# A change to a kernel

A Trainium2 kernel in raw Bass. Each change is traced through the code before it is run; then its result is given, and at the end why.

## The inputs

From the reference program:

~~~python
kernel_name = 'mk_decoder_preln_d2_seqx_r4_838b66'
~~~

The reference program's inputs, by name, type and shape:

~~~text
x: float32 [16, 256, 256]
ctx_768: float32 [16, 120, 192]
L0_attn_in_proj_w: float32 [768, 256]
L0_attn_out_proj_w: float32 [256, 256]
L0_attn_ln_gamma: float32 [256]
L0_attn_ln_beta: float32 [256]
L0_xattn_wq: float32 [256, 256]
L0_xattn_bq: float32 [256]
L0_xattn_wk: float32 [256, 192]
L0_xattn_bk: float32 [256]
L0_xattn_wv: float32 [256, 192]
L0_xattn_bv: float32 [256]
L0_xattn_wo: float32 [256, 256]
L0_xattn_bo: float32 [256]
L0_ffn_kernel: float32 [256, 256]
L0_ffn_bias: float32 [256]
L0_ffn_a: float32 [256, 16]
L0_ffn_b: float32 [16, 256]
L1_attn_q_w: float32 [256, 256]
L1_attn_q_b: float32 [256]
L1_attn_k_w: float32 [256, 256]
L1_attn_k_b: float32 [256]
L1_attn_v_w: float32 [256, 256]
L1_attn_v_b: float32 [256]
L1_attn_o_w: float32 [256, 256]
L1_attn_o_b: float32 [256]
L1_attn_qn_scale: float32 [256]
L1_attn_kn_scale: float32 [256]
L1_xattn_Wq: float32 [256, 256]
L1_xattn_bq: float32 [256]
L1_xattn_Wk: float32 [192, 256]
L1_xattn_bk: float32 [256]
L1_xattn_Wv: float32 [192, 256]
L1_xattn_bv: float32 [256]
L1_ffn_expert_weights: float32 [64, 256, 256]
L1_ffn_hyperplanes: float32 [256, 6]
~~~

## The kernel

This version passes the check below. Parts that the changes do not touch are left out, as marked.

~~~python
from contextlib import ExitStack
import numpy as np
import concourse.bass as bass
from concourse import mybir
ALU = mybir.AluOpType
ACT = mybir.ActivationFunctionType
F32 = mybir.dt.float32
BF16 = mybir.dt.bfloat16
I32 = mybir.dt.int32
AX_X = mybir.AxisListType.X
P = 128
B = 16
S = 256
D = 256
H = 16
HD = D // H
TT = S // P
KT = D // P
SC = 120
C = 192
HH = P // HD
BF_PARTS = 3
PAIRS = [(0, 0), (0, 1), (1, 0), (0, 2), (2, 0), (1, 1)]
STACK = len(PAIRS) * HD
STACK_M = STACK + BF_PARTS
# ... lines 26 to 30 left out
CHUNKS = B * TT
# ... lines 32 to 43 left out
def over_batches(eng, step):
    step(-1, 1, False, True)
    step(0, 0, True, True)
    with eng.Fori(0, B // 2 - 1) as i:
        step(2 * i + 1, 1, True, True)
# ... lines 49 to 65 stand in the diff
    def __init__(self, nc):
        self.nc, self.held = nc, []
    def __enter__(self):
        return self
# ... lines 70 to 72 left out
    def __exit__(self, *_):
        self.nc.clear_and_free_semaphores(self.held)
        self.nc.all_engine_barrier()
def known(n, *values):
    return isinstance(n, int) and n in values
# ... lines 78 to 92 left out
def norm_factors(pool, own_sem, t, second_eps, factors_ok):
# ... lines 94 to 108 left out
    i.then_inc(factors_ok, 1)
def normalise_rows(dve, t, z, n, which=0):
    for tt in range(TT):
        i = dve.tensor_scalar(z[:, tt * D:(tt + 1) * D], t["x"][:, tile_at(n, tt)],
                              t["mv"][:, bass.ds(n * (TT * 2) + tt * 2, 1)], t["factors"][:, which, bass.ds(n * TT + tt, 1)],
                              ALU.subtract, ALU.mult)
    return i
def setup_stage(nc, t, d):
    with ExitStack() as ctx:
        stage_sems = ctx.enter_context(StageSemaphores(nc))
        sem = lambda name: stage_sems.new(name)
        sb = lambda name, shape, dt: ctx.enter_context(nc.sbuf_tensor(name, shape, dt))
        raw = sb("raw", [P, len(W_NAMES), 2, D], F32)
        st = sb("st", [P, CHUNKS, 6], F32)
        rows = sb("rows", [1, 5, D], F32)
# ... lines 124 to 161 left out
        def _(sp):
            for j, name in enumerate(W_NAMES):
                src = w_src[name]
                sp.dma_start(raw[:, j, :, 0:src.shape[1]], src.rearrange("(t p) f -> p t f", p=P)).then_inc(w_in, 16)
            sp.dma_start(ffn_w[:, :, :], d["ffn_w"].rearrange("(t p) f -> p t f", p=P)).then_inc(small_in, 16)
            sp.dma_start(lora_a[:, :, :], d["ffn_a"].rearrange("(t p) f -> p t f", p=P)).then_inc(small_in, 16)
            sp.dma_start(lora_b[:, :], d["ffn_b"]).then_inc(small_in, 16)
            sp.dma_start(t["hyper"][:, :, :], d["hyper"].rearrange("(t p) f -> p t f", p=P)).then_inc(small_in, 16)
            sp.dma_start(t["c_wq"][:, :, :], d["c_wq"].rearrange("(t p) f -> p t f", p=P)).then_inc(small_in, 16)
            for name in ("c_wk", "c_wv"):
                sp.dma_start(t[name][:, 0, :], d[name][0:P, :]).then_inc(small_in, 16)
                sp.dma_start(t[name][0:C - P, 1, :], d[name][P:C, :]).then_inc(small_in, 16)
            sp.dma_start(t["cos"][:, :], d["cos"]).then_inc(small_in, 16)
            sp.dma_start(t["sin"][:, :], d["sin"]).then_inc(small_in, 16)
# ... lines 176 to 183 left out
        def _(act):
# ... lines 185 to 198 left out
        def _(pool):
# ... lines 200 to 209 left out
        def _(dve):
# ... lines 211 to 282 left out
        def _(pe):
# ... lines 284 to 320 left out
def attention_stage(nc, t, d, kind):
    cross, sigmoid = kind == "cross", kind == "sigmoid"
    SK = SC if cross else S
    KC = 1 if cross else TT
    KP = SC if cross else P
    NC = 4 * KC
# ... lines 327 to 331 left out
    with ExitStack() as ctx:
        pre = kind + "_"
        stage_sems = ctx.enter_context(StageSemaphores(nc))
        sem = lambda name: stage_sems.new(pre + name)
        sb = lambda name, shape, dt: ctx.enter_context(nc.sbuf_tensor(pre + name, shape, dt))
        st = sb("st", [P, TT, 8], F32)
        z = sb("z", [P, TT * D], F32)
        zT = sb("zT", [P, KT, S], F32)
# ... lines 340 to 346 left out
        qstack, kstack, v = t["qstack"], t["kstack"], t["v"]
        if cross:
            cx = sb("cx", [SC, C], F32)
            cxT = sb("cxT", [P, 2, SC], F32)
# ... lines 351 to 356 left out
        else:
# ... lines 358 to 360 left out
            nT = sb("nT", [BF_PARTS * H, S], BF16)
        pre_bank = [ctx.enter_context(nc.psum_tensor(f"{pre}bank{i}", [P, 512], F32)) for i in range(2)]
        sT = [ctx.enter_context(nc.psum_tensor(f"{pre}sT{i}", [P, 4 * S], F32)) for i in range(2)]
        od = [ctx.enter_context(nc.psum_tensor(f"{pre}od{i}", [P, 2, S], F32)) for i in range(2)]
        factors_ok, pool_own = sem("factors_ok"), sem("pool_own")
        z_ok = sem("z_ok")
# ... lines 367 to 370 left out
        zT_ps, zT_ok = sem("zT_ps"), sem("zT_ok")
        proj_ps = {"q": sem("q_ps"), "k": sem("k_ps")}
# ... lines 373 to 377 left out
        v_ps, v_ok = sem("v_ps"), sem("v_ok")
        sT_ps, p_ok = sem("sT_ps"), sem("p_ok")
        pv_ps, attn_ok = sem("pv_ps"), sem("attn_ok")
        out_ps, res_ok, bo_ok = sem("out_ps"), sem("res_ok"), sem("bo_ok")
        cx_dma, cx_ps, cx_ok = (sem("cx_dma"), sem("cx_ps"), sem("cx_ok")) if cross else (None,) * 3
        s_ps, max_ok, n_ok = (sem("s_ps"), sem("max_ok"), sem("n_ok")) if not sigmoid else (None,) * 3
        nT_ps, nT_ok, n_dma = (sem("nT_ps"), sem("nT_ok"), sem("n_dma")) if not sigmoid else (None,) * 3
        tok_ok, rot_ok, tokq_ps, tokk_ps = (
            (sem("tok_ok"), sem("rot_ok"), sem("tokq_ps"), sem("tokk_ps")) if sigmoid else (None,) * 4)
# ... lines 387 to 392 left out
        if not sigmoid:
            jobs.update({("s", i): (1, max_ok, NS, i + 1) for i in range(NS)})
            jobs.update(nT=(1, nT_ok, 1, 1))
        order = list(jobs)
        def bank(job):
            return pre_bank[order.index(job) % 2]
        def bank_free(pe, job, n):
            mine = order.index(job)
# ... lines 401 to 407 stand in the diff
            half, par = c // KC // 2, c // KC % 2
            return half, par, [(g, 8 * half + 2 * g + par, ((2 * g + par) * KT + half)) for g in range(4)]
        block = ctx.enter_context(nc.Block())
        @block.sync
# ... lines 412 to 418 stand in the diff
                        sp.wait_ge(cx_ps, l)
                        alone(sp, passed)
                    sp.dma_start(cx[:, :], d["ctx"][bass.ds(l, 1), :, :].rearrange("b s c -> (b s) c")
                                 ).then_inc(cx_dma, 16)
                if not do_m:
                    return
                if sigmoid and not known(m, 0):
                    sp.wait_ge(sT_ps, n * NC + 1)
                    alone(sp, passed)
# ... lines 428 to 449 stand in the diff
                    own[0] += 1
                    i.then_inc(rope_own, 1)
                    pool.wait_ge(rope_own, l * 4 + own[0])
                if do_n and kind != "self":
                    pool.wait_ge(z_ok, n + 1)
                    bias = t["bc_x_o" if cross else "bc_l_o"]
                    for tt in range(TT):
                        x_t = t["x"][:, tile_at(n, tt)]
                        i = pool.tensor_tensor(x_t, x_t, bias[:, :], ALU.add)
                    i.then_inc(bo_ok, 1)
                if not do_l:
                    return
                if sigmoid:
                    for j, which in enumerate("qk"):
                        pool.wait_ge(tok_ok, 2 * l + j + 1)
                        if not known(l, 0):
                            pool.wait_ge(proj_ps[which], l)
                        pair = lambda a: a[:, :].rearrange("p (x two h) -> p x two h", two=2, h=HH)
                        link(pool.tensor_tensor(tok_cos[j][:, :], tok[j][:, :], t["cos"][:, :], ALU.mult))
                        pool.tensor_tensor(pair(tok_sin[j])[:, :, 0], pair(tok[j])[:, :, 1], pair(t["sin"])[:, :, 0], ALU.mult)
                        link(pool.tensor_tensor(pair(tok_sin[j])[:, :, 1], pair(tok[j])[:, :, 0], pair(t["sin"])[:, :, 1], ALU.mult))
                        i = pool.tensor_tensor(tok_rot[j][:, :], tok_cos[j][:, :], tok_sin[j][:, :], ALU.add)
                        i.then_inc(rot_ok, 1)
                for which in "qk":
                    pool.wait_ge(second_ok[which], l + 1)
                    p3 = parts[which][parity]
                    pool.tensor_tensor(p3[2][:, :], rest[which][:, :], p3[1][:, :], ALU.subtract).then_inc(parts_ok[which], 1)
            over_batches_ahead(pool, step)
        @block.scalar
        def _(act):
# ... lines 480 to 486 left out
            def transposed_rows(l):
                act.wait_ge(zT_ps, l + 1)
                if not known(l, 0):
                    act.wait_ge(v_ps, l)
                act.activation(zT[:, :, :].rearrange("p k s -> p (k s)"), bank("z")[:, :], ACT.Identity).then_inc(zT_ok, 1)
            def transposed_context(l):
                act.wait_ge(cx_ps, l + 1)
                if not known(l, 0):
                    act.wait_ge(v_ps, l)
                act.activation(cxT[:, 0, :], bank("cx")[:, 0:SC], ACT.Identity)
                act.activation(cxT[0:C - P, 1, :], bank("cx")[0:C - P, SC:2 * SC], ACT.Identity).then_inc(cx_ok, 1)
            def first_part(l, parity, which):
                act.wait_ge(proj_ps[which], l + 1)
                if not known(l, 0, 1):
                    act.wait_ge(stack_dma[which], (l - 1) * STACKED)
                w = width[which]
                dst = parts[which][parity][0]
                if sigmoid:
                    i = act.activation(dst[:, :], bank(which)[:, 0:KT * w], ACT.Identity)
                else:
                    col = t[("col_x_b" if cross else "col_in_") + which]
                    for j in range(KT):
                        i = act.activation(dst[:, j * w:(j + 1) * w], bank(which)[:, j * w:(j + 1) * w], ACT.Identity,
                                           bias=col[:, j:j + 1])
                i.then_inc(first_ok[which], 1)
# ... lines 512 to 538 stand in the diff
                            transposed_rows(l)
                        elif job == "cx":
                            transposed_context(l)
                        elif job.endswith("first"):
                            first_part(l, parity, job[0])
                        else:
                            second_part(l, parity, job[0])
            over_batches_ahead(act, step)
        @block.vector
        def _(dve):
            passed = sem("dve_passed")
            def rows(l):
                if known(l, 0):
                    dve.wait_ge(factors_ok, 1)
                else:
                    dve.wait_ge(zT_ps, l)
                normalise_rows(dve, t, z, l, 2 if kind == "self" else 0).then_inc(z_ok, 1)
# ... lines 556 to 560 left out
                    i = dve.scalar_tensor_tensor(tok[j][:, tt * D:(tt + 1) * D], bank("tokq" if j == 0 else "tokk")[:, tt * D:(tt + 1) * D],
                                                 t["factors"][:, 1, bass.ds(l * TT + tt, 1)],
                                                 t["bc_l_q" if j == 0 else "bc_l_k"][:, :], ALU.mult, ALU.add)
                i.then_inc(tok_ok, 1)
            def values(m, parity):
                dve.wait_ge(v_ps, m + 1)
                if not known(m, 0, 1):
                    dve.wait_ge(pv_ps, (m - 1) * NC)
                bias = t["bc_x_v" if cross else "bc_l_v" if sigmoid else "bc_in_v"]
                for k in range(KC):
                    src = bank("v")[0:KP, k * D:(k + 1) * D].rearrange("p (x two c) -> p x two c", two=2, c=HD)
                    b = bias[0:KP, :].rearrange("p (x two c) -> p x two c", two=2, c=HD)
                    for par in range(2):
                        dst = v[parity][0:KP, k, :, par * 48:par * 48 + HD]
                        i = dve.tensor_tensor(dst, src[:, :, par, :], b[:, :, par, :], ALU.add)
                i.then_inc(v_ok, 1)
            def left_over(l, parity, which):
                dve.wait_ge(first_ok[which], l + 1)
                if not known(l, 0):
                    dve.wait_ge(parts_ok[which], l)
                w = width[which]
                first = parts[which][parity][0]
# ... lines 583 to 589 left out
                i.then_inc(rest_ok[which], 1)
            def maxima(m, i):
                dve.wait_ge(s_ps, m * NS + i + 1)
# ... lines 593 to 608 left out
            def normalise(n, half):
# ... lines 610 to 615 left out
                dve.wait_ge(pv_ps, n * NC + (half + 1) * NC // 2)
                if not known(n, 0):
                    dve.wait_ge(out_ps, n)
# ... lines 619 to 624 left out
            def residual(n):
                dve.wait_ge(out_ps, n + 1)
# ... lines 627 to 629 left out
                dve.tensor_tensor(x_n, od[0][:, :, :].rearrange("p a s -> p (a s)"), x_n, ALU.add).then_inc(res_ok, 1)
            def stats(n):
                own = [0]
                def link(i):
                    own[0] += 1
                    i.then_inc(stats_own, 1)
                    dve.wait_ge(stats_own, n * 3 + own[0])
# ... lines 637 to 646 stand in the diff
                    values(m, 1 - parity)
                if do_l and sigmoid:
                    token_major(l, 0)
                    token_major(l, 1)
# ... lines 651 to 656 stand in the diff
                    for i in range(NS // 2):
                        maxima(m, i)
                if do_n:
                    normalise(n, 0)
                if do_l and sigmoid:
                    left_over(l, parity, "q")
                    left_over(l, parity, "k")
                if do_m and not sigmoid:
                    for i in range(NS // 2, NS):
                        maxima(m, i)
                    max_parts(m)
                if do_n:
                    normalise(n, 1)
            over_batches_ahead(dve, step)
        @block.tensor
        def _(pe):
            passed = sem("pe_passed")
            ident = t["ident"]
            def prepare(job, n, parity):
                m, l = n + 1, n + 2
                if job == "z":
                    pe.wait_ge(z_ok, l + 1)
# ... lines 679 to 683 left out
                    i.then_inc(zT_ps, 1)
                elif job == "cx":
# ... lines 686 to 688 left out
                    pe.transpose(bank("cx")[0:C - P, SC:2 * SC], cx[:, P:C], ident[0:SC, 0:SC]).then_inc(cx_ps, 1)
# ... lines 690 to 698 left out
                elif job in ("q", "k"):
                    w, wd = WQ if job == "q" else WK, width[job]
                    pe.wait_ge(zT_ok, l + 1)
                    if cross and job == "k":
                        pe.wait_ge(cx_ok, l + 1)
# ... lines 704 to 710 left out
                elif job in ("tokq", "tokk", "v"):
                    w = {"tokq": WQ, "tokk": WK, "v": WV}[job]
                    pe.wait_ge(cx_ok if cross else zT_ok, (m if job == "v" else l) + 1)
# ... lines 714 to 719 left out
                    i.then_inc({"tokq": tokq_ps, "tokk": tokk_ps, "v": v_ps}[job], 1)
# ... lines 721 to 728 left out
                else:
# ... lines 730 to 739 left out
                    i.then_inc(s_ps, 1)
            def scores(n, c, parity):
                if not (known(n, 0) and c < 2):
                    pe.wait_ge(p_ok, n * NC + c - 1)
# ... lines 744 to 749 left out
            def times_values(n, c, parity):
# ... lines 751 to 753 left out
                pe.wait_ge(p_ok, n * NC + c + 1)
                kt = c % KC
                first = c % (NC // 2) == 0
# ... lines 757 to 763 left out
            def project(n):
                pe.wait_ge(attn_ok, TT * (n + 1))
                for tt in range(TT):
                    for k in range(KT):
                        i = pe.matmul(od[0][:, tt, :], attnT[:, k, tt * P:(tt + 1) * P], t["wT"][:, WO, k, :],
                                      start=(k == 0), stop=(k == KT - 1))
                i.then_inc(out_ps, 1)
# ... lines 771 to 792 stand in the diff
                    pe.wait_ge(v_ok, n + 1)
                    if not sigmoid:
                        pe.wait_ge(n_dma, 16 * (n + 1))
                for c in range(NC + 1):
                    if do_n and c < NC:
# ... lines 798 to 807 stand in the diff
        stage_sems = ctx.enter_context(StageSemaphores(nc))
        sem = lambda name: stage_sems.new("ffn_" + name)
        sb = lambda name, shape, dt: ctx.enter_context(nc.sbuf_tensor("ffn_" + name, shape, dt))
        st = sb("st", [P, TT, 8], F32)
        z = [sb(f"z{i}", [P, TT * D], F32) for i in range(2)]
        zT = [sb(f"zT{i}", [P, KT * S], F32) for i in range(2)]
        zT_bank = [ctx.enter_context(nc.psum_tensor(f"ffn_zT_bank{i}", [P, 512], F32)) for i in range(2)]
        out_bank = [ctx.enter_context(nc.psum_tensor(f"ffn_out_bank{i}", [P, 512], F32)) for i in range(2)]
        factors_ok, pool_own, z_ok, zT_ps, zT_ok, out_ps, res_ok, bo_ok, dve_own = map(
            sem, ("factors_ok", "pool_own", "z_ok", "zT_ps", "zT_ok", "out_ps", "res_ok", "bo_ok", "dve_own"))
        block = ctx.enter_context(nc.Block())
# ... lines 819 to 838 stand in the diff
                    i = dve.tensor_tensor(x_n, out_bank[parity][:, :], x_n, ALU.add)
# ... lines 840 to 846 stand in the diff
            norm_factors(pool, pool_own, t, None, factors_ok)
            def step(n, parity, main, pre):
                if main:
                    pool.wait_ge(z_ok, n + 1)
                    for tt in range(TT):
                        x_t = t["x"][:, tile_at(n, tt)]
                        i = pool.tensor_tensor(x_t, x_t, t["bc_ffn"][:, :], ALU.add)
                    i.then_inc(bo_ok, 1)
            over_batches(pool, step)
        @block.scalar
        def _(act):
            def step(n, parity, main, pre):
                m = n + 1
                if pre:
                    act.wait_ge(zT_ps, m + 1)
                    if not known(m, 0, 1):
                        act.wait_ge(out_ps, m - 1)
                    act.activation(zT[1 - parity][:, :], zT_bank[1 - parity][:, :], ACT.Identity).then_inc(zT_ok, 1)
            over_batches(act, step)
        @block.tensor
        def _(pe):
            passed = sem("pe_passed")
            def step(n, parity, main, pre):
                m = n + 1
                if pre:
                    pe.wait_ge(z_ok, m + 1)
                    if not known(m, 0, 1):
                        pe.wait_ge(zT_ok, m - 1)
                    for k in range(KT):
                        for tt in range(TT):
                            i = pe.transpose(zT_bank[1 - parity][:, k * S + tt * P:k * S + (tt + 1) * P],
                                             z[1 - parity][:, tt * D + k * P:tt * D + (k + 1) * P], t["ident"][:, :])
                    i.then_inc(zT_ps, 1)
                if main:
                    pe.wait_ge(zT_ok, n + 1)
                    if not known(n, 0, 1):
                        pe.wait_ge(res_ok, n - 1)
                    for tt in range(TT):
                        for k in range(KT):
                            i = pe.matmul(out_bank[parity][:, tt * D:(tt + 1) * D],
                                          zT[parity][:, k * S + tt * P:k * S + (tt + 1) * P], t["ffn"][:, k, :],
                                          start=(k == 0), stop=(k == KT - 1))
                    i.then_inc(out_ps, 1)
            over_batches(pe, step)
def single_head_stage(nc, t, d):
    SCALE = D ** -0.5
    with ExitStack() as ctx:
        stage_sems = ctx.enter_context(StageSemaphores(nc))
        sem = lambda name: stage_sems.new("one_" + name)
        sb = lambda name, shape, dt: ctx.enter_context(nc.sbuf_tensor("one_" + name, shape, dt))
        st = sb("st", [P, TT, 8], F32)
        z = sb("z", [P, TT * D], F32)
        zT = sb("zT", [P, KT, S], F32)
        cx = sb("cx", [SC, C], F32)
        cxT = sb("cxT", [P, 2, SC], F32)
# ... lines 902 to 910 left out
        pre_bank = [ctx.enter_context(nc.psum_tensor(f"one_pre{i}", [P, 512], F32)) for i in range(2)]
        s_bank = ctx.enter_context(nc.psum_tensor("one_s_bank", [P, 512], F32))
        pT_bank = ctx.enter_context(nc.psum_tensor("one_pT_bank", [P, 512], F32))
        out_bank = ctx.enter_context(nc.psum_tensor("one_out_bank", [P, 512], F32))
        factors_ok, pool_own = map(sem, ("factors_ok", "pool_own"))
        (z_ok, dve_own, main_own, zT_ps, zT_ok, cx_dma, cx_ps, cx_ok, q_ps, q_ok, k_ps, k_ok, v_ps, v_ok, s_ps,
         max_ok, exp_ok, pT_ps, pT_ok, out_ps, res_ok) = map(sem, (
# ... lines 918 to 921 left out
        def _(sp):
            passed = sem("sp_passed")
            def step(n, parity, main, pre):
                m = n + 1
                if pre:
                    if main:
                        sp.wait_ge(cx_ps, m)
                        alone(sp, passed)
                    sp.dma_start(cx[:, :], d["ctx"][bass.ds(m, 1), :, :].rearrange("b s c -> (b s) c")
                                 ).then_inc(cx_dma, 16)
            over_batches(sp, step)
        @block.gpsimd
        def _(pool):
            norm_factors(pool, pool_own, t, None, factors_ok)
# ... lines 936 to 967 stand in the diff
                    dve.wait_ge(out_ps, n + 1)
                    for tt in range(TT):
                        x_t = t["x"][:, tile_at(n, tt)]
                        i = dve.scalar_tensor_tensor(x_t, out_bank[:, tt * D:(tt + 1) * D], rden[:, tt:tt + 1], x_t,
                                                     ALU.mult, ALU.add)
# ... lines 973 to 983 stand in the diff
                        act.wait_ge(pT_ps, n)
                        act.wait_ge(res_ok, n)
                    for tt in range(TT):
                        i = act.activation(probs[:, tt, :], s_bank[:, tt * SC:(tt + 1) * SC], ACT.Exp,
# ... lines 988 to 1002 stand in the diff
                    for j in range(KT):
                        i = act.activation(qT[1 - parity][:, j, :], pre_bank[0][:, j * S:(j + 1) * S], ACT.Identity,
                                           bias=t["col_c_bq"][:, j:j + 1])
                    i.then_inc(q_ok, 1)
                    act.wait_ge(k_ps, m + 1)
                    for j in range(KT):
                        i = act.activation(kT[1 - parity][:, j, :], pre_bank[1][:, j * SC:(j + 1) * SC], ACT.Identity,
                                           bias=t["col_c_bk"][:, j:j + 1])
                    i.then_inc(k_ok, 1)
                if main:
                    act.wait_ge(pT_ps, n + 1)
                    if not known(n, 0):
                        act.wait_ge(out_ps, n)
                    act.activation(pT[:, :], pT_bank[0:SC, 0:S], ACT.Identity).then_inc(pT_ok, 1)
            over_batches(act, step)
        @block.tensor
        def _(pe):
            passed = sem("pe_passed")
            ident = t["ident"]
            def step(n, parity, main, pre):
                m, par = n + 1, 1 - parity
                if main:
# ... lines 1025 to 1032 left out
                    i.then_inc(s_ps, 1)
                if pre:
                    pe.wait_ge(z_ok, m + 1)
# ... lines 1036 to 1041 left out
                    i.then_inc(zT_ps, 1)
# ... lines 1043 to 1046 left out
                    pe.transpose(pre_bank[1][0:C - P, SC:2 * SC], cx[:, P:C], ident[0:SC, 0:SC]).then_inc(cx_ps, 1)
                    pe.wait_ge(zT_ok, m + 1)
# ... lines 1049 to 1052 left out
                    i.then_inc(q_ps, 1)
                    pe.wait_ge(cx_ok, m + 1)
# ... lines 1055 to 1063 left out
                    i.then_inc(v_ps, 1)
                if main:
# ... lines 1066 to 1078 left out
                    i.then_inc(out_ps, 1)
            over_batches(pe, step)
def expert_stage(nc, t, d):
    RING = 4
    with ExitStack() as ctx:
        stage_sems = ctx.enter_context(StageSemaphores(nc))
        sem = lambda name: stage_sems.new("moe_" + name)
        sb = lambda name, shape, dt: ctx.enter_context(nc.sbuf_tensor("moe_" + name, shape, dt))
        st = sb("st", [P, TT, 8], F32)
        z = [sb(f"z{i}", [P, TT * D], F32) for i in range(2)]
        zT_all = sb("zT_all", [P, B * KT * S], F32)
        zT = [sb(f"zT{i}", [P, KT, P], F32) for i in range(RING)]
        col_sums = sb("col_sums", [P, B * KT * TT], F32)
        emb = sb("emb", [P, KT, B, TT], F32)
        work = sb("work", [CHUNKS, 8, NB], F32)
        one = sb("one", [CHUNKS, 8], F32)
# ... lines 1095 to 1100 stand in the diff
        factors_ok, pool_own = map(sem, ("factors_ok", "pool_own"))
        (z_ok, dve_own, zT_ps, zT_ok, sum_ok, emb_ok, hash_ps, hash_own, picked_ok, picked_dma, w_dma0, w_dma1, w_dma2,
         w_dma3, zcopy_ok, out_ps, res_ok, store) = map(sem, (
# ... lines 1104 to 1109 stand in the diff
                step(0, slot, slot)
            with eng.Fori(1, CHUNKS // RING) as i:
                for slot in range(RING):
                    step(i, i * RING + slot, slot)
        @block.sync
        def _(sp):
            sp.wait_ge(picked_ok, 1)
            sp.dma_start(picked_row[:, :], picked[:, :]).then_inc(picked_dma, 16)
            sp.wait_ge(picked_dma, 16)
            def step(i, c, slot):
# ... lines 1120 to 1126 stand in the diff
            over_chunks(sp, step)
        @block.gpsimd
        def _(pool):
            passed = sem("pool_passed")
            norm_factors(pool, pool_own, t, None, factors_ok)
            pool.wait_ge(zT_ok, B)
            def step(i, c, slot):
                if not known(i, 0):
                    pool.wait_ge(out_ps, c - RING + 1)
                base = i * (RING // TT * KT * S) + (slot // TT) * (KT * S) + (slot % TT) * P
                alone(pool, passed)
                for k in range(KT):
                    j = pool.tensor_copy(zT[slot][:, k, :], zT_all[:, bass.ds(base + k * S, P)])
                j.then_inc(zcopy_ok, 1)
            over_chunks(pool, step)
        @block.vector
        def _(dve):
            passed = sem("dve_passed")
            def step(n, parity, main, pre):
                m = n + 1
                if pre:
                    if known(m, 0):
                        dve.wait_ge(factors_ok, 1)
                    if not known(m, 0, 1):
                        dve.wait_ge(zT_ps, m - 1)
                    normalise_rows(dve, t, z[1 - parity], m).then_inc(z_ok, 1)
                if main:
                    dve.wait_ge(zT_ok, n + 1)
                    dve.tensor_reduce(col_sums[:, bass.ds(n * (KT * TT), KT * TT)],
                                      zT_all[:, bass.ds(n * (KT * S), KT * S)].rearrange("p (x s) -> p x s", s=P),
                                      AX_X, ALU.add).then_inc(sum_ok, 1)
# ... lines 1158 to 1163 left out
            dve.wait_ge(sum_ok, B)
# ... lines 1165 to 1182 left out
            link(dve.tensor_tensor(cand, tie, powers, ALU.add))
# ... lines 1184 to 1186 left out
            link(dve.tensor_reduce(one[:, 3:4], flipped, AX_X, ALU.add))
            link(dve.tensor_tensor(one[:, 4:5], one[:, 0:1], one[:, 2:3], ALU.add))
            link(dve.tensor_scalar(one[:, 5:6], one[:, 3:4], -2.0, None, ALU.mult))
            link(dve.tensor_tensor(one[:, 6:7], one[:, 4:5], one[:, 5:6], ALU.add))
# ... lines 1191 to 1200 stand in the diff
                m = n + 1
                if pre:
                    act.wait_ge(zT_ps, m + 1)
                    act.activation(zT_all[:, bass.ds(m * (KT * S), KT * S)], zT_bank[1 - parity][:, :],
                                   ACT.Identity).then_inc(zT_ok, 1)
            over_batches(act, step)
            def chunk(i, c, slot):
# ... lines 1208 to 1212 left out
            act.wait_ge(store, 16 * CHUNKS)
        @block.tensor
        def _(pe):
            passed = sem("pe_passed")
            def step(n, parity, main, pre):
                m = n + 1
                if pre:
                    pe.wait_ge(z_ok, m + 1)
                    if not known(m, 0, 1):
                        pe.wait_ge(zT_ok, m - 1)
                    for k in range(KT):
                        for tt in range(TT):
                            i = pe.transpose(zT_bank[1 - parity][:, k * S + tt * P:k * S + (tt + 1) * P],
                                             z[1 - parity][:, tt * D + k * P:tt * D + (k + 1) * P], t["ident"][:, :])
                    i.then_inc(zT_ps, 1)
            over_batches(pe, step)
            pe.wait_ge(emb_ok, 1)
            for k in range(KT):
                i = pe.matmul(hash_bank[0:CHUNKS, 0:NB], emb[:, k].rearrange("p b t -> p (b t)"), t["hyper"][:, k, :],
                              start=(k == 0), stop=(k == KT - 1))
# ... lines 1233 to 1245 stand in the diff
    with ExitStack() as ctx:
        def sb(name, shape, dt):
            return ctx.enter_context(nc.sbuf_tensor(name, shape, dt))
        t = {"x": sb("x_res", [P, CHUNKS * D], F32),
# ... lines 1250 to 1257 left out
             "qstack": [sb(f"qstack{i}", [STACK_M, H * S], BF16) for i in range(2)],
# ... lines 1259 to 1302 left out
~~~

## The check

Each version is built for the chip and then run in the instruction-level simulator with its race detector on. The run must end, and the outputs must be finite and agree with the reference within bounds. A version can fail by a data race, a semaphore race, a deadlock, NaN or inf, wrong values, a read of memory that it has not written, or a refusal by the build. The simulator fills memory that was never written with NaN and refuses most reads of bytes that still belong to an earlier tile.

## Change 1, to the kernel above

~~~diff
--- before.py
+++ after.py
@@ -49,17 +49,15 @@
         step(2 * i + 2, 0, True, True)
     step(B - 1, 1, True, False)
 def over_batches_ahead(eng, step):
-    for n in range(-2, 1):
+    for n in range(-3, 1):
         step(n, n % 2)
     with eng.Fori(0, B // 2 - 2) as i:
         step(2 * i + 1, 1)
         step(2 * i + 2, 0)
     for n in range(B - 3, B + 1):
         step(n, n % 2)
-def doing(n):
-    if not isinstance(n, int):
-        return True, True, True, True
-    return tuple(0 <= n + ahead < B for ahead in (-1, 0, 1, 2))
+def doing(n, ahead):
+    return not isinstance(n, int) or 0 <= n + ahead < B
 def alone(eng, passed):
     eng.sem_inc(passed, 1)
 class StageSemaphores:
@@ -401,7 +399,7 @@
             for back, others in ((0, order[:mine]), (1, order), (2, order)):
                 for other in reversed(others):
                     ahead, s, per, val = jobs[other]
-                    if order.index(other) % 2 == mine % 2 and doing(n - back)[ahead + 1]:
+                    if order.index(other) % 2 == mine % 2 and doing(n - back, ahead):
                         pe.wait_ge(s, (n - back + ahead) * per + val)
                         return
         def heads(c):
@@ -412,7 +410,7 @@
         def _(sp):
             passed = sem("sp_passed")
             def step(n, parity):
-                _, _, do_m, do_l = doing(n)
+                do_m, do_l = doing(n, 1), doing(n, 2)
                 m, l = n + 1, n + 2
                 if cross and do_l:
                     if not known(l, 0):
@@ -428,22 +426,20 @@
                 elif not known(m, 0, 1):
                     sp.wait_ge(sT_ps, n * NC)
                     alone(sp, passed)
+                elif known(m, 1):
+                    sp.wait_ge(s_ps, 1)
                 for which, stack in (("q", qstack), ("k", kstack)):
                     sp.wait_ge(parts_ok[which], m + 1)
                     for r, pair in enumerate(PAIRS):
                         src = parts[which][1 - parity][pair[0 if which == "q" else 1]]
                         dst = stack[1 - parity][r * HD:(r + 1) * HD, 0:H * width[which]]
                         sp.dma_start(dst.rearrange("c (h x) -> c h x", h=HH), src[:, :]).then_inc(stack_dma[which], 16)
-                if not sigmoid:
-                    sp.wait_ge(nT_ok, m + 1)
-                    dst = qstack[1 - parity][STACK:STACK_M, :].rearrange("c (h x) -> c h x", h=H)
-                    sp.dma_start(dst, nT[:, :]).then_inc(n_dma, 16)
             over_batches_ahead(sp, step)
         @block.gpsimd
         def _(pool):
             norm_factors(pool, pool_own, t, {"self": EPS_LN, "cross": None, "sigmoid": EPS_RMS}[kind], factors_ok)
             def step(n, parity):
-                _, do_n, _, do_l = doing(n)
+                do_n, do_l = doing(n, 0), doing(n, 2)
                 l = n + 2
                 own = [0]
                 def link(i):
@@ -512,27 +508,30 @@
             def second_part(l, parity, which):
                 act.wait_ge(rest_ok[which], l + 1)
                 act.activation(parts[which][parity][1][:, :], rest[which][:, :], ACT.Identity).then_inc(second_ok[which], 1)
-            def maxima_rows(m):
+            def maxima_rows(m, parity):
                 act.wait_ge(nT_ps, m + 1)
                 if not known(m, 0):
                     act.wait_ge(n_dma, 16 * m)
                 act.activation(nT[:, :], bank("nT")[0:BF_PARTS * H, 0:S // 2].bitcast(BF16), ACT.Identity).then_inc(nT_ok, 1)
+                act.wait_ge(nT_ok, m + 1)
+                dst = qstack[parity][STACK:STACK_M, :].rearrange("c (h x) -> c h x", h=H)
+                act.dma_start(dst, nT[:, :]).then_inc(n_dma, 16)
             if sigmoid:
-                plan = {0: ["z"], 5: ["q first"], 6: ["k first", "q second"], 7: ["k second"]}
+                plan = {-1: ["z"], 5: ["q first"], 6: ["k first", "q second"], 7: ["k second"]}
             elif cross:
-                plan = {0: ["z", "cx"], 1: ["q first", "k first"], 2: ["q second", "k second"], 3: ["nT"]}
+                plan = {-1: ["z", "cx"], 1: ["q first", "k first"], 2: ["q second", "k second"], 3: ["nT"]}
             else:
-                plan = {0: ["z"], 1: ["q first"], 2: ["k first", "q second"], 3: ["k second"], 7: ["nT"]}
+                plan = {-1: ["z"], 1: ["q first"], 2: ["k first", "q second"], 3: ["k second"], 7: ["nT"]}
             def step(n, parity):
-                _, do_n, do_m, do_l = doing(n)
+                do_n, do_m, do_l = doing(n, 0), doing(n, 1), doing(n, 2)
                 m, l = n + 1, n + 2
-                for c in range(NC):
-                    if do_n:
+                for c in range(-1, NC):
+                    if do_n and c >= 0:
                         exp(n, c)
                     for job in plan.get(c, []):
                         if job == "nT":
                             if do_m:
-                                maxima_rows(m)
+                                maxima_rows(m, 1 - parity)
                         elif not do_l:
                             continue
                         elif job == "z":
@@ -637,10 +636,8 @@
                 dve.wait_ge(res_ok, n + 1)
                 link(tile_stats(dve, passed, link, t["x"], n, st, t["mv"]))
             def step(n, parity):
-                late, do_n, do_m, do_l = doing(n)
+                late, do_n, do_m, do_l = (doing(n, ahead) for ahead in (-1, 0, 1, 2))
                 m, l = n + 1, n + 2
-                if do_l:
-                    rows(l)
                 if late:
                     residual(n - 1)
                 if do_m:
@@ -651,6 +648,8 @@
                 if do_l and not sigmoid:
                     left_over(l, parity, "q")
                     left_over(l, parity, "k")
+                if doing(n, 3):
+                    rows(n + 3)
                 if late:
                     stats(n - 1)
                 if do_m and not sigmoid:
@@ -771,22 +770,23 @@
             def group(*numbers):
                 return [("s", i) for i in numbers]
             if sigmoid:
-                plan = {0: (["v", "z"], []), 1: (["tokq"], ["tokk"]), 5: (["q"], []), 6: (["k"], [])}
+                plan = {0: (["v", "z"], [], []), 1: ([], ["tokq"], ["tokk"]), 5: ([], ["q"], []), 6: ([], ["k"], [])}
             elif cross:
-                plan = {0: (["v", "z", "cx"], []), 1: (["q"], ["k"]), 2: (group(0, 1), group(2, 3)),
-                        3: (group(4, 5), group(6, 7)), 4: ([], ["nT"])}
+                plan = {0: (["v", "z", "cx"], [], []), 1: ([], ["q"], ["k"]), 2: ([], group(0, 1), group(2, 3)),
+                        3: ([], group(4, 5), group(6, 7)), 4: ([], [], ["nT"])}
             else:
-                plan = {0: (["v", "z"], []), 1: (["q"], ["k"]), 3: (group(0, 1), group(2, 3)),
-                        4: (group(4, 5), group(6, 7)), 5: (group(8, 9), group(10, 11)),
-                        6: (group(12, 13), group(14, 15)), 7: ([], ["nT"])}
-            planned = [job for c in range(NC + 1) for jj in plan.get(c, ((), ())) for job in jj]
+                plan = {0: (["v", "z"], [], []), 1: ([], ["q"], ["k"]), 2: ([], [], group(0, 1)),
+                        3: ([], group(2, 3), group(4, 5)), 4: ([], group(6, 7), group(8)),
+                        5: ([], group(9, 10), group(11, 12)), 6: ([], group(13, 14), group(15)), 7: ([], [], ["nT"])}
+            planned = [job for c in range(NC + 1) for jj in plan.get(c, ()) for job in jj]
             assert planned == order, (planned, order)
             def step(n, parity):
-                late, do_n, do_m, do_l = doing(n)
+                late, do_n, do_m, do_l = (doing(n, ahead) for ahead in (-1, 0, 1, 2))
                 def prepare_group(c, which):
-                    for job in plan.get(c, ((), ()))[which]:
+                    for job in plan.get(c, ((), (), ()))[which]:
                         if (do_m, do_l)[jobs[job][0] - 1]:
                             prepare(job, n, parity)
+                prepare_group(0, 0)
                 if do_n:
                     pe.wait_ge(stack_dma["q"], (n + 1) * STACKED)
                     pe.wait_ge(stack_dma["k"], (n + 1) * STACKED)
@@ -798,10 +798,10 @@
                         scores(n, c, parity)
                     if c == 0 and late:
                         project(n - 1)
-                    prepare_group(c, 0)
+                    prepare_group(c, 1)
                     if do_n and c >= 1:
                         times_values(n, c - 1, parity)
-                    prepare_group(c, 1)
+                    prepare_group(c, 2)
             over_batches_ahead(pe, step)
 def linear_stage(nc, t, d):
     with ExitStack() as ctx:
@@ -819,20 +819,20 @@
         @block.vector
         def _(dve):
             passed = sem("dve_passed")
-            def step(n, parity, main, pre):
-                m = n + 1
+            def step(n, parity):
+                l = n + 2
                 own = [0]
                 def link(i):
                     own[0] += 1
                     i.then_inc(dve_own, 1)
                     dve.wait_ge(dve_own, n * 3 + own[0])
-                if pre:
-                    if known(m, 0):
+                if doing(n, 2):
+                    if known(l, 0):
                         dve.wait_ge(factors_ok, 1)
-                    if not known(m, 0, 1):
-                        dve.wait_ge(zT_ps, m - 1)
-                    normalise_rows(dve, t, z[1 - parity], m).then_inc(z_ok, 1)
-                if main:
+                    if not known(l, 0, 1):
+                        dve.wait_ge(zT_ps, l - 1)
+                    normalise_rows(dve, t, z[parity], l).then_inc(z_ok, 1)
+                if doing(n, 0):
                     dve.wait_ge(out_ps, n + 1)
                     dve.wait_ge(bo_ok, n + 1)
                     x_n = t["x"][:, at(n)]
@@ -840,7 +840,7 @@
                     i.then_inc(res_ok, 1)
                     dve.wait_ge(res_ok, n + 1)
                     link(tile_stats(dve, passed, link, t["x"], n, st, t["mv"]))
-            over_batches(dve, step)
+            over_batches_ahead(dve, step)
         @block.gpsimd
         def _(pool):
             passed = sem("pool_passed")
@@ -936,32 +936,33 @@
         @block.vector
         def _(dve):
             passed = sem("dve_passed")
-            def step(n, parity, main, pre):
-                m = n + 1
+            def step(n, parity):
+                m, l = n + 1, n + 2
                 own = [0]
                 def link(i):
                     own[0] += 1
                     i.then_inc(dve_own, 1)
                     dve.wait_ge(dve_own, n * 3 + own[0])
-                if main:
+                if doing(n, 0):
                     dve.wait_ge(s_ps, n + 1)
                     i = dve.tensor_reduce(nmax[:, :], s_bank[:, 0:TT * SC].rearrange("p (t k) -> p t k", t=TT),
                                           AX_X, ALU.max, negate=True)
                     i.then_inc(main_own, 1)
                     dve.wait_ge(main_own, 2 * n + 1)
                     dve.tensor_scalar(nbias[:, :], nmax[:, :], SCALE, None, ALU.mult).then_inc(max_ok, 1)
-                if pre:
-                    if main:
-                        dve.wait_ge(zT_ps, m)
+                if doing(n, 2):
+                    if known(l, 0):
+                        dve.wait_ge(factors_ok, 1)
                     else:
-                        dve.wait_ge(factors_ok, 1)
-                    normalise_rows(dve, t, z, m).then_inc(z_ok, 1)
+                        dve.wait_ge(zT_ps, l)
+                    normalise_rows(dve, t, z, l).then_inc(z_ok, 1)
+                if doing(n, 1):
                     dve.wait_ge(v_ps, m + 1)
                     if not known(m, 0, 1):
                         dve.wait_ge(out_ps, m - 1)
                     dve.tensor_tensor(v[1 - parity][:, :], pre_bank[0][0:SC, 0:D], t["bc_c_v"][0:SC, :],
                                       ALU.add).then_inc(v_ok, 1)
-                if main:
+                if doing(n, 0):
                     dve.wait_ge(exp_ok, n + 1)
                     dve.reciprocal(rden[:, :], sums[:, :]).then_inc(main_own, 1)
                     dve.wait_ge(main_own, 2 * n + 2)
@@ -973,11 +974,21 @@
                     i.then_inc(res_ok, 1)
                     dve.wait_ge(res_ok, n + 1)
                     link(tile_stats(dve, passed, link, t["x"], n, st, t["mv"]))
-            over_batches(dve, step)
+            over_batches_ahead(dve, step)
         @block.scalar
         def _(act):
             def step(n, parity, main, pre):
                 m = n + 1
+                if pre:
+                    act.wait_ge(zT_ps, m + 1)
+                    if main:
+                        act.wait_ge(q_ps, m)
+                    act.activation(zT[:, :, :].rearrange("p k s -> p (k s)"), pre_bank[0][:, :], ACT.Identity).then_inc(zT_ok, 1)
+                    act.wait_ge(cx_ps, m + 1)
+                    if main:
+                        act.wait_ge(v_ps, m)
+                    act.activation(cxT[:, 0, :], pre_bank[1][:, 0:SC], ACT.Identity)
+                    act.activation(cxT[0:C - P, 1, :], pre_bank[1][0:C - P, SC:2 * SC], ACT.Identity).then_inc(cx_ok, 1)
                 if main:
                     act.wait_ge(max_ok, n + 1)
                     if not known(n, 0):
@@ -988,15 +999,6 @@
                                            bias=nbias[:, tt:tt + 1], scale=SCALE, accum_out=sums[:, tt:tt + 1])
                     i.then_inc(exp_ok, 1)
                 if pre:
-                    act.wait_ge(zT_ps, m + 1)
-                    if main:
-                        act.wait_ge(q_ps, m)
-                    act.activation(zT[:, :, :].rearrange("p k s -> p (k s)"), pre_bank[0][:, :], ACT.Identity).then_inc(zT_ok, 1)
-                    act.wait_ge(cx_ps, m + 1)
-                    if main:
-                        act.wait_ge(v_ps, m)
-                    act.activation(cxT[:, 0, :], pre_bank[1][:, 0:SC], ACT.Identity)
-                    act.activation(cxT[0:C - P, 1, :], pre_bank[1][0:C - P, SC:2 * SC], ACT.Identity).then_inc(cx_ok, 1)
                     act.wait_ge(q_ps, m + 1)
                     if not known(m, 0, 1):
                         act.wait_ge(s_ps, m - 1)
@@ -1095,6 +1097,7 @@
         picked = sb("picked", [CHUNKS, 2], I32)
         picked_row = sb("picked_row", [1, 2 * CHUNKS], I32)
         experts = [sb(f"experts{i}", [P, 2, KT, D], F32) for i in range(RING)]
+        both = [sb(f"both{i}", [P, KT, D], F32) for i in range(RING)]
         zT_bank = [ctx.enter_context(nc.psum_tensor(f"moe_zT_bank{i}", [P, 512], F32)) for i in range(2)]
         out_bank = [ctx.enter_context(nc.psum_tensor(f"moe_out_bank{i}", [P, 512], F32)) for i in range(RING)]
         hash_bank = ctx.enter_context(nc.psum_tensor("moe_hash", [P, 512], F32))
@@ -1104,6 +1107,7 @@
              "z_ok", "dve_own", "zT_ps", "zT_ok", "sum_ok", "emb_ok", "hash_ps", "hash_own", "picked_ok", "picked_dma",
              "w_dma0", "w_dma1", "w_dma2", "w_dma3", "zcopy_ok", "out_ps", "res_ok", "store"))
         w_dma = [w_dma0, w_dma1, w_dma2, w_dma3]
+        both_ok = sem("both_ok")
         block = ctx.enter_context(nc.Block())
         def over_chunks(eng, step):
             for slot in range(RING):
@@ -1120,7 +1124,7 @@
                 for j in range(2):
                     e = sp.value_load(picked_row[0:1, bass.ds(c * 2 + j, 1)], min_val=0, max_val=E_COUNT - 1)
                     if not known(i, 0) and j == 0:
-                        sp.wait_ge(out_ps, c - RING + 1)
+                        sp.wait_ge(both_ok, c - RING + 1)
                     sp.dma_start(experts[slot][:, j, :, :],
                                  d["experts"][bass.ds(e, 1), :, :].rearrange("e (t p) f -> p (e t) f", p=P)
                                  ).then_inc(w_dma[slot], 16)
@@ -1191,10 +1195,19 @@
             dve.tensor_copy(picked[:, 0:1], one[:, 0:1])
             dve.tensor_copy(picked[:, 1:2], one[:, 6:7]).then_inc(picked_ok, 1)
             def chunk(i, c, slot):
+                dve.wait_ge(w_dma[slot], i * 32 + 32)
+                if not known(i, 0):
+                    dve.wait_ge(out_ps, c - RING + 1)
+                pair = experts[slot]
+                dve.tensor_tensor(both[slot][:, :, :], pair[:, 0], pair[:, 1], ALU.add).then_inc(both_ok, 1)
+                if not (known(i, 0) and slot == 0):
+                    output(c - 1, (slot - 1) % RING)
+            def output(c, slot):
                 dve.wait_ge(out_ps, c + 1)
                 x_c = t["x"][:, bass.ds(c * D, D)]
                 dve.scalar_tensor_tensor(x_c, out_bank[slot][:, 0:D], 0.5, x_c, ALU.mult, ALU.add).then_inc(res_ok, 1)
             over_chunks(dve, chunk)
+            output(CHUNKS - 1, RING - 1)
         @block.scalar
         def _(act):
             def step(n, parity, main, pre):
@@ -1233,13 +1246,12 @@
             i.then_inc(hash_ps, 1)
             def chunk(i, c, slot):
                 pe.wait_ge(zcopy_ok, c + 1)
-                pe.wait_ge(w_dma[slot], i * 32 + 32)
+                pe.wait_ge(both_ok, c + 1)
                 if not known(i, 0):
                     pe.wait_ge(res_ok, c - RING + 1)
-                for j in range(2):
-                    for k in range(KT):
-                        m = pe.matmul(out_bank[slot][:, 0:D], zT[slot][:, k, :], experts[slot][:, j, k, :],
-                                      start=(j == 0 and k == 0), stop=(j == 1 and k == KT - 1))
+                for k in range(KT):
+                    m = pe.matmul(out_bank[slot][:, 0:D], zT[slot][:, k, :], both[slot][:, k, :],
+                                  start=(k == 0), stop=(k == KT - 1))
                 m.then_inc(out_ps, 1)
             over_chunks(pe, chunk)
 def decoder_kernel(nc, d):
~~~

### Trace

1. The hunks, in order.
 - `over_batches_ahead` starts at -3. `doing` takes one `ahead`. `bank_free` follows the new signature.
 - Attention SP: the `n_dma` transfer leaves, and `elif known(m, 1): sp.wait_ge(s_ps, 1)` arrives. Pool uses the new `doing`.
 - Attention ACT: `maxima_rows` issues the `nT` to `qstack` DMA itself, and jobs `z` and `cx` move to c = -1.
 - Attention DVE: `rows(n + 3)` runs after `left_over`, in place of `rows(l)` at the step's head.
 - Attention PE: three groups per c. The group `["v","z"(,"cx")]` is issued before the stack waits, `scores` and `project(n - 1)`.
 - FFN DVE and single-head DVE: rows run two batches ahead. Single-head ACT: `zT` and `cxT` copies precede `exp`.
 - MoE: new `both` [P, KT, D] times 4 and `both_ok`; DVE adds the expert pair, PE uses two matmuls, SP waits on `both_ok`, and `output` lags one chunk.

2. Loop ranges. The steps are -3 to 0, then i = 0..5 giving 1..12, then 13..16. At n = 12, `n + 3` = 15 is below B. At n = 13, `doing(13, 3)` is false. Parity of -3 is 1, and 1, 2 keep parities 1, 0. At n = -3 the aheads -1, 0, 1, 2 are all false, so SP returns at `if not do_m` and ACT hits `continue`; only DVE acts, with `rows(0)`. The range closes.

3. Is `z` overwritten too early by `rows(n + 3)`? `rows(L)` waits `zT_ps >= L`, so batch L-1 has been transposed. At n = -2, `rows(1)` waits `zT_ps >= 1`, given by PE step -2, which needs `z_ok >= 1` from DVE step -3. At n = 5, `rows(8)` waits `zT_ps >= 8`, given by job `z` with l = 7 in PE step 5. At n = 12, `rows(15)` waits 15. The single buffer is covered.

4. SP's new wait: is `s_ps` None for sigmoid? Sigmoid with m = 1 is taken by `if sigmoid and not known(m, 0)`, and with m = 0 no later branch fires. In the other kinds, `s_ps >= 1` comes from PE step -1. Closed.

5. The `nT` DMA on the ACT queue. `act.wait_ge(nT_ok, m + 1)` stands between the ACTIVATE and the DMA that reads it, so the read follows completion. Reuse of `nT` waits `n_dma >= 16*m`. Does it overwrite `qstack[1-parity]` rows still read by scores of batch n-1? ACT issues it after `exp(n, 3)` or `exp(n, 7)`, whose inputs are score matmuls of batch n. The Trainium skill (TensorE) states that matmuls complete in program order, so those of n-1 are done. The `exp` wait itself is left out. For m = 1 the other slot has no earlier scores. No fault is shown here.

6. Job order. Self gives v, z, q, k, s0..s15, nT, the same sequence as before the change; sigmoid gives v, z, tokq, tokk, q, k; cross gives v, z, cx, q, k, s0..s7, nT. The assertion on `order` holds, as all three flattened sequences are unchanged.

7. PE in self and sigmoid, with `v` and `z` now before `project(n - 1)`: can either wait on something behind the project? In self, v uses bank 0 and its predecessor is nT (index 20) of step n-1, cleared by ACT there. z uses bank 1 and its predecessor is s15 (index 19), cleared by DVE maxima of step n-1. In sigmoid the predecessors are q and k, indexes 4 and 5, cleared by DVE in step n-1. The data waits are `zT_ok >= n+2`, from ACT step n-1, and `z_ok >= n+3`, from DVE step n-1. Nothing here needs DVE step n. These stages proceed.

8. PE in cross: the same question with `cx` in the group. Indexes are v 0, z 1, cx 2. `pre_bank[order.index(job) % 2]` gives v bank 0, cx bank 0. For cx, `bank_free` scans `order[:2]` reversed: z has the other remainder, v matches, and `doing(n, 1)` is true. So it waits for v's evacuation in the same step. The evacuation is `values(m, ...)`, which does `dve.tensor_tensor(dst, src..., b..., ALU.add)` and `i.then_inc(v_ok, 1)`; the needed value is n + 2.

9. What must DVE do before that `v_ok`? Its step is `if late: residual(n - 1)`, then `if do_m:` leading to `values(m, 1 - parity)`. `residual(n - 1)` begins `dve.wait_ge(out_ps, n)` after substitution. `out_ps` is incremented only by `project`, and `project(n - 1)` runs on PE at `if c == 0 and late`, now after `prepare_group(0, 0)`.

10. First trips by hand in cross.
 - n = -2: v is skipped because `do_m` is false. z and cx run for l = 0.
 - n = -1: v for m = 0. cx waits `v_ok >= 1`. DVE has `late` false, so values(0) runs at once and cx proceeds.
 - n = 0: `doing(0, -1)` is false, so values(1) runs without a residual. `v_ok` reaches 2 and cx proceeds.
 - n = 1: PE issues v(2), z(3), then cx(3) must wait `v_ok >= 3`. DVE enters `residual(0)`, waiting `out_ps >= 1`. PE has not reached `project(0)`, which is behind cx. DVE cannot reach `values(2)`, so `v_ok` stays 2.
 PE waits on DVE and DVE waits on PE.

11. Could another path break the cycle? Before the change, the group with cx came after `project(n - 1)` within c = 0, so `out_ps` was given first. ACT and Pool never increment `out_ps` or `v_ok`. The lines of `prepare` that call `bank_free` for cx, and the `jobs` entry of v, are left out. Yet cx transposes write the bank DVE reads in `values`, so some wait on that evacuation must exist in a passing version, and `bank_free` is the function defined for it. The hunk alters neither.

12. FFN: `z[parity]` for l = n+2 has the parity PE reads as `z[1 - parity]` one step later. Its reuse wait `zT_ps >= l-1` covers batch l-2. Main part unchanged. Closes.

13. Single head: DVE step n waits `zT_ps >= n+2`, from PE step n, whose `z_ok` need was met in DVE step n-1. ACT now copies `zT` before `exp`. PE emits scores n before transposes m, and DVE's max needs only `s_ps`, so no cycle appears in the printed lines.

14. MoE: `both[slot]` is written after `w_dma[slot] >= i*32+32`, and reused after `out_ps >= c-3`. SP refills after `both_ok >= c-3`, which is the add of chunk c-4. PE chunk c waits `both_ok >= c+1`, and `output(c-1)` waits `out_ps >= c`, already issued ahead. The tail `output(31, 3)` completes the count of 32. Growth is 4 x 2 x 256 x 4 = 8 KiB per partition; the stage's total cannot be formed from the printed lines. Both add inputs are in SBUF at partition 0, which is legal for VectorE.

15. Weighing. Self and sigmoid order cleanly. The cross stage locks at n = 1 on every schedule: PE at cx waiting `v_ok >= 3`, DVE at `residual(0)` waiting `out_ps >= 1`. The waits are fixed by program order on each engine, so timing cannot avoid them. No other fault was found. The forecast is a hang.

Verdict before the run: it deadlocks (chance of passing: 4 in 100).

### Result

The version deadlocked.

~~~text
DeadlockException: Deadlock detected!
simulate(): machine quiescent with 11 timeline(s) still parked — deadlock:
  Core 0: PE waits for DVE, DVE waits for PE.
  The program has branches, so an instruction said to be still to come may never run.
  Core 0: PE is stuck at I-4401 (Matmult, kernel.py:687): cross_v_ok (Sem122) is 2 and must be >= 3. DVE I-3659 (TensorTensor, kernel.py:574) would add 1, but comes 6 instructions after I-3644, where DVE is stuck; 3 more instructions would add to it.
  Core 0: DVE is stuck at I-3644 (EventSemaphore, just before kernel.py:629): cross_out_ps (Sem127) is 0 and must be >= 1. PE I-4426 (Matmult, kernel.py:767) would add 1, but comes 14 instructions after I-4401, where PE is stuck; 5 more instructions would add to it.
  Core 0: SP is stuck at I-3122 (EventSemaphore, just before kernel.py:419): cross_cx_ps (Sem131) is 3 and must be >= 4. PE I-4402 (Matmult, kernel.py:688) would add 1, but comes 1 instruction after I-4401, where PE is stuck; 2 more instructions would add to it.
  Core 0: ACT is stuck at I-3362 (EventSemaphore, just before kernel.py:492): cross_cx_ps (Sem131)
~~~

## Trying a fix

Step 10 found it: PE's `cx` transpose (line 687) needs `cross_v_ok` 3 and sees 2, while DVE before line 629 needs `cross_out_ps` 1 and sees 0. SP's wait on `cross_cx_ps` follows. Only `cx` must return behind `project(n - 1)`; `v` and `z` may stay ahead.

~~~diff
--- before.py
+++ after.py
@@ -773,5 +773,5 @@
                 plan = {0: (["v", "z"], [], []), 1: ([], ["tokq"], ["tokk"]), 5: ([], ["q"], []), 6: ([], ["k"], [])}
             elif cross:
-                plan = {0: (["v", "z", "cx"], [], []), 1: ([], ["q"], ["k"]), 2: ([], group(0, 1), group(2, 3)),
+                plan = {0: (["v", "z"], ["cx"], []), 1: ([], ["q"], ["k"]), 2: ([], group(0, 1), group(2, 3)),
                         3: ([], group(4, 5), group(6, 7)), 4: ([], [], ["nT"])}
             else:
~~~

PE now issues `project(n - 1)` before `cx`, so DVE can leave `residual(n - 1)` and run `values(m, ...)`. `scores(n, 0)` and that project need only work of step n - 1, so ACT's early `cx` copy closes no cycle. The flattened order is unchanged and the assertion holds. No count or space changes. The risk left is a race or deadlock in later stages, or behind left-out lines, that this lock hid. Chance of passing: 85 in 100.

The patched version passed the check.

The run confirms that the cross cycle is gone and that nothing later in the check fails; the patched version was not run on a chip. The patch cures the fault and gives up only the early place of `cx`, while `v` and `z` stay ahead of the project. "Only `cx` must return" holds just while DVE keeps `residual(n - 1)` before `values(m, ...)`; that order is another place where the cycle could be cut. That `scores(n, 0)` needs only work of step n - 1 rests partly on left-out lines of `scores`; the passing run bears out only that no cycle remains.

## Why change 1 failed

The deciding rule comes from the code: a wait must not need an increment that another engine gives only after a signal lying behind that wait. Before the change, PE issued `project(n - 1)` ahead of the whole group, and that protected the DVE order of `residual` before `values`. A chip would hang too: the Trainium skill's page on debugging hangs names unsatisfiable semaphore waits as a cause. Not run on a chip.

The trace in hindsight. The forecast of a hang was right. Steps 8 to 10 decided it, and they hold. Step 11 rested on left-out lines, the `bank_free` call for `cx` and the `jobs` entry of `v`; the message settles that `cx` waits on `v_ok`. Step 1 is false for sigmoid where it places `rows(n + 3)` after `left_over`: there `left_over` comes later, after `normalise(n, 0)`. This does not touch the cross cycle. Step 7 names the engine that clears each bank, but the `jobs` entries for `q` and `k` are left out, so that part is not shown. Step 5 left the `exp` wait unseen and step 13 rested partly on left-out PE lines. The patched version keeps the ACT-issued DMA, the single-head order and the expert stage of steps 5, 13 and 14, and it passed, so under the simulator those doubts are settled; on a chip they are not run. No second fault showed.

To carry over. When work on one engine is moved ahead of an instruction that signals another, list each wait inside the moved group, bank-reuse waits included, and check that the engine supplying each increment does not first wait, directly or through another engine, for the signal now placed behind it. Run the first trip where every conditional part is active, since the prologue trips can pass.
